# A change to a kernel

A Trainium2 kernel in raw Bass. Each change is traced through the code before it is run; then its result is given, and at the end why.

## The inputs

From the reference program:

~~~python
kernel_name = 'mk_xattn_seq_d2_seqx_r8_13e8ea'
~~~

The reference program's inputs, by name, type and shape:

~~~text
x: float32 [4, 256, 256]
ctx_2048: float32 [4, 512, 256]
mask_Bx1xSxS2_ff0: float32 [4, 1, 256, 512]
mask_BxS2_bf1: bool [4, 512]
L0_xattn_Wq: float32 [256, 256]
L0_xattn_bq: float32 [256]
L0_xattn_Wk: float32 [256, 64]
L0_xattn_bk: float32 [64]
L0_xattn_Wv: float32 [256, 64]
L0_xattn_bv: float32 [64]
L0_xattn_Wo: float32 [256, 256]
L0_xattn_bo: float32 [256]
L0_xattn_gamma: float32 [256]
L0_xattn_beta: float32 [256]
L1_xattn_ln1_w: float32 [256]
L1_xattn_ln1_b: float32 [256]
L1_xattn_q_w: float32 [256, 256]
L1_xattn_q_b: float32 [256]
L1_xattn_k_w: float32 [256, 256]
L1_xattn_k_b: float32 [256]
L1_xattn_v_w: float32 [256, 256]
L1_xattn_v_b: float32 [256]
L1_xattn_cproj_w: float32 [256, 256]
L1_xattn_cproj_b: float32 [256]
L1_xattn_ln2_w: float32 [256]
L1_xattn_ln2_b: float32 [256]
L1_xattn_fc_w: float32 [256, 1024]
L1_xattn_fc_b: float32 [1024]
L1_xattn_proj_w: float32 [1024, 256]
L1_xattn_proj_b: float32 [256]
~~~

## The kernel

This version passes the check below. Parts that the changes do not touch are left out, as marked.

~~~python
from contextlib import ExitStack
import numpy as np
import concourse.bass as bass
from concourse import mybir
ALU = mybir.AluOpType
ACT = mybir.ActivationFunctionType
AX = mybir.AxisListType
F32 = mybir.dt.float32
BF16 = mybir.dt.bfloat16
I32 = mybir.dt.int32
U8 = mybir.dt.uint8
B, LQ, LK, D = 4, 256, 512, 256
P = 128
QT, KT, C = LQ // P, LK // P, D // P
INNER = 4 * D
FT = INNER // P
HD = (8, 16)
NH = (32, 16)
NG = (8, 16)
KF = tuple(g * d for g, d in zip(NG, HD))
UH = 8
NU = tuple(h // UH for h in NH)
STEPS = 4
BANKS = 4
SR, TR = 3, 2
LAG = 8
PR = 3
VW = 32
Q_PART = (0, 0, 0, 1, 1, 2)
K_PART = (0, 1, 2, 0, 1, 0)
PAIRS = len(Q_PART)
PROD = tuple(PAIRS * d for d in HD)
M_ROW = 96
MASK_ROW = M_ROW + 3
HALVES, HALF = 2, 64
UG = NG[0] // HALVES
GH = NH[0] // NG[0]
H_ROWS = PROD[0]
HM_ROWS = PROD[0] + 3
BANK_ORDER = ((0, 2, 1, 3), (0, 1, 2, 3))
CS = 4
WIDE = UH * (LK + LQ)
SCALE = tuple(float(d) ** -0.5 for d in HD)
FAR = float(2.0 ** 127)
EPS = (1e-6, 1e-5, 1e-5)
UNITS = [(0, b, u) for b in range(B) for u in range(NU[0])] + [(1, b, u) for b in range(B) for u in range(NU[1])]
L1_FIRST = B * NU[0]
BATCH_STEPS = NU[0] * STEPS
ALL = len(UNITS) * STEPS
LB = LAG * BANKS
SLOTS = ALL * BANKS
UNIT_SLOTS = STEPS * BANKS
BATCH_SLOTS = BATCH_STEPS * BANKS
L1_SLOT = L1_FIRST * UNIT_SLOTS
PV_AT = 1
BURST_AT, BURST = 3, 3
WARM = 18
SPACING = 10
EV_AT = 2
EVACUATE = [(STEPS * n + STEPS - 1 + LAG + 1) * BANKS + EV_AT for n in range(len(UNITS))]
LAST_PV = EVACUATE[-1]
LN_AT = (2, 7, 10)
MAX_AT = 3
WRITE_AT = 6
PARTS = {"k0": 4, "q0": 4, "v": 2, "k1": 4, "q1": 4, "c0": 4, "a": 1, "y": 1, "w": 4, "f": 4, "p": 8, "m": 1, "o": 1, "flag": 1}
def parts_of(n):
    return PARTS[n] if n in PARTS else PARTS[n[:2]] if n[:2] in PARTS else PARTS[n[0]]
def schedule():
    used, pieces, order = {}, {}, []
    small = [(UNIT_SLOTS * (n + 1) + MAX_AT, "m", n) for n in range(len(UNITS))]
    small += [(EVACUATE[n] + 5, "o", n) for n in range(len(UNITS))]
    small.sort()
    large = [(n, b) for b in range(B) for n in ("k0", "q0", "v0", "v1", "v2", "v3", "k1_0", "k1_1")]
    for b in range(B):
# ... lines 75 to 80 left out
        used[op] = -1
    large = [op for op in large if op not in first]
    def ready(n, b):
        last = {0: (b + 1) * NU[0] - 1, 1: L1_FIRST + (b + 1) * NU[1] - 1}
        after = {"k0": lambda: [(("k1_1", b - 2), 14)] if b > 1 else [],
                 "q0": lambda: [(("q0", b - 1), 12)], "v": lambda: [(("k0", b), 0)], "k1": lambda: [(("k0", b), 0)],
                 "a0": lambda: [(("o", last[0]), 2)] + ([(("q1", b - 1), 0)] if b else []), "w0": lambda: [(("a0", b), 1)],
                 "y1": lambda: [(("w0", b), LN_AT[2] + (5 if b < B - 1 else 1))], "q1": lambda: [(("y1", b), 1)],
                 "a1": lambda: [(("o", last[1]), 2), (("f3", b - 1) if b else ("q1", B - 1), 0)], "w1": lambda: [(("a1", b), 1)],
                 "y2": lambda: [(("w1", b), LN_AT[0] + 3)], "f": lambda: [(("y2", b), 1)] + ([(("p1", b - 1), 0)] if b else []) + [((f"f{i}", b), 0) for i in range(int(n[1]))],
                 "p": lambda: [(("f3", b), 1)] + [((f"p{i}", b), 0) for i in range(int(n[1]))], "c0": lambda: []}
        key = n if n in after else n[:2] if n[:2] in after else n[0]
        at = {"k0": BATCH_SLOTS * (b - 1) + 4, "q0": BATCH_SLOTS * (b - 1) + 8, "v": BATCH_SLOTS * (b - 1) + 16,
              "k1": BATCH_SLOTS * b + 20, "c0": 40}.get(key, 0)
        for op, d in after[key]():
            if op not in used:
                return None
            at = max(at, used[op] + d)
        return at
    def due(n, b):
        key = n if n in ("k0", "q0", "c0") else n[:2] if n[:2] == "k1" else n[0]
        return {"k0": BATCH_SLOTS * b - 44, "q0": BATCH_SLOTS * b - 36, "v": BATCH_SLOTS * b + 16, "c0": 80,
                "k1": BATCH_SLOTS * b + 56 if b < B - 1 else L1_SLOT + 56}.get(key, (ready(n, b) or 0) + (2 if n[0] in "awy" else 16))
    bank_of, bank_free, last_bank, now = {}, [0, 0], (len(first) - 1) % 2, None
    for i, op in enumerate(first):
        bank_of[op] = i % 2
    def next_bank(busy):
        if busy is not None:
            return 1 - bank_of[busy]
        return last_bank if bank_free[last_bank] < bank_free[1 - last_bank] else 1 - last_bank
    def start(op, busy):
        nonlocal last_bank
        bank = next_bank(busy)
        bank_of[op], last_bank = bank, bank
        order.append(op)
    def finish(op, k):
        used[op] = k + 1
        bank_free[bank_of[op]] = k + 3
        n, b = op
        if n in ("f0", "f2") and k <= LAST_PV:
            bank_free[bank_of[op]] = SLOTS * 2
        if n in ("f1", "f3") and k <= LAST_PV:
            other = (f"f{int(n[1]) - 1}", b)
            used[other] = k + 1
            bank_free[bank_of[other]] = k + 3
    k, cut, held = 0, -SPACING, None
    while small or large or now:
        row = pieces.setdefault(k, [])
        while small and small[0][0] <= k and not held and (over or bank_free[next_bank(now and now[0])] <= k + 2):
            _, n, b = small.pop(0)
            start((n, b), now and now[0])
            row.append((n, b, 0))
            finish((n, b), k)
        over = k > LAST_PV
        if k < L1_SLOT + LB:
            credit = BURST - 1 * len(row) if k % BANKS == BURST_AT else 0
        else:
            credit = 1 if over else 0 if k % BANKS == PV_AT else 3
        while credit > 0:
            if now is None:
                can = [(due(*op), i, op) for i, op in enumerate(large) if ready(*op) is not None and ready(*op) <= k
                       and held in (None, op)
                       and (op[0][:2] not in ("k0", "q0", "k1", "q1") or k >= cut + SPACING)]
                if not can or bank_free[next_bank(None)] > k and not over:
                    break
# ... lines 146 to 152 left out
            credit -= 0 if over else 1
            if now[1] == parts_of(op[0]):
                finish(op, k)
                held = (f"f{int(op[0][1]) + 1}", op[1]) if op[0] in ("f0", "f2") and not over else None
                if op[0][:2] in ("k0", "q0", "k1", "q1"):
                    cut = k
                now = None
# ... lines 160 to 170 left out
OPS, PLACE, PIECES, END = schedule()
AT = {(n, b): t for t, n, b in OPS}
SPLITS = [(AT[n, b], n, b) for _, n, b in OPS if n in ("k0", "q0", "k1_0", "k1_1", "q1")]
SPLIT = {(n, b): i for i, (_, n, b) in enumerate(SPLITS)}
def split_at(i):
    at = SPLITS[i][0]
    return at if at < 0 else at + 1 if at % UNIT_SLOTS <= 6 else UNIT_SLOTS * -(-at // UNIT_SLOTS)
def write_at(i):
    return max(split_at(i) + WRITE_AT + 4 * (i > 0 and split_at(i) == split_at(i - 1)), SPLITS[i][0])
def halves(i):
    return C if SPLITS[i][1][0] == "q" else 1
def ops_at(t, names=None):
    return [(n, b) for s, n, b in OPS if s == t and (names is None or n in names)]
COL = {}
for _n, _w in (("bq0", C), ("bk0", 1), ("bv0", C), ("bq1", C), ("bk1", C), ("bv1", C), ("ln1w", C), ("ln1b", C),
               ("ln2w", C), ("ln2b", C), ("fcb", FT)):
    COL[_n] = (sum(w for _, w in COL.values()), _w)
NCOL = sum(w for _, w in COL.values())
ROW = {n: i for i, n in enumerate(("bo", "gamma", "beta", "cb", "pb"))}
def build(nc, xT, x, ctxT, mask, keymask, keymaskT, Wq0, Wk0, Wv, Wo0, Wq1, Wk1, Wc1, fcw, pjw, cols, rows, eye, out):
    with ExitStack() as ctx:
        def sb(name, shape, dt=F32):
            return ctx.enter_context(nc.sbuf_tensor(name, shape, dt))
        def sem(name):
            return ctx.enter_context(nc.semaphore(name))
# ... lines 196 to 206 left out
        col = sb("col", [P, NCOL])
# ... lines 208 to 211 left out
        c0 = sb("c0", [P, 2, D])
        halfm = sb("halfm", [P, QT])
# ... lines 214 to 225 left out
        pf = sb("pf", [P, PR, LK])
        parts = sb("parts", [P, PR, 3, LK], BF16)
# ... lines 228 to 247 left out
        ve = sb("ve", [P, 3, QT])
        rstd = sb("rstd", [P, 3, QT])
        g = sb("g", [P, FT, LQ])
        bvb = g[:, 0:2, :].rearrange("p l (c m) -> p l c m", c=C)
        y = sb("y", [P, QT, D])
        sc = [ctx.enter_context(nc.psum_tensor(f"sc{i}", [P, LK], F32)) for i in range(SR)]
        stb = [ctx.enter_context(nc.psum_tensor(f"st{i}", [P, LK], F32)) for i in range(TR)]
        outp = ctx.enter_context(nc.psum_tensor("outp", [P, LK], F32))
        misc = [ctx.enter_context(nc.psum_tensor(f"misc{i}", [P, LK], F32)) for i in range(2)]
        D_ROWS = (H_ROWS, MASK_ROW + 1)
        kd = tuple(nc.dram_tensor(f"kd{l}", [B, D_ROWS[l], NG[l], LK], BF16).ap() for l in range(2))
        qd = tuple(nc.dram_tensor(f"qd{l}", [B, D_ROWS[l], NH[l], LQ], BF16).ap() for l in range(2))
        def keys0(b):
            return stack0[:, b % 2, 0:UG * LK].rearrange("p (u k) -> p u k", u=UG)
        def queries0(b):
            return stack0[:, b % 2, UG * LK:WIDE].rearrange("p (h q) -> p h q", q=LQ)
        def slot1(n):
            return (n - L1_FIRST) % CS
        def queries1(n):
            s = slot1(n)
            if s < 2:
                return qs1[:, s]
            return stack0[:, s - 2, UH * LK:WIDE].rearrange("p (h t) -> p h t", h=UH)
        def keys1(n):
            s = slot1(n)
            if s < 2:
                return ks1[:, s]
            return stack0[:, s - 2, 0:UH * LK].rearrange("p (h t) -> p h t", h=UH)
        def half_rows(half, rows):
            return slice(half * HALF, half * HALF + rows)
        def score_place(k):
            layer = UNITS[k // (2 * UH)][0]
            c = k % (2 * UH)
            half = 1 - c % HALVES if layer == 0 else 0
            h, t = divmod(c // HALVES, QT) if layer == 0 else divmod(c, QT)
            return half, h, t
        W_COUNT = (3, 1, 1, 3, 1, 2, 1)
# ... lines 285 to 287 left out
        s_pinit = sem("pool_setup_step")
        s_kmr = sem("keymask_row_ready")
        s_dinit = sem("dve_setup_done")
        s_const = sem("consts_ready")
# ... lines 292 to 302 left out
        s_dve = sem("dve_step")
        s_wr = [sem(f"parts_written{i}") for i in range(PR)]
        s_rows = sem("constant_rows_written")
        s_st0 = [sem(f"stack0_in{i}") for i in range(2)]
        s_stu = sem("stack0_first_unit_in")
# ... lines 308 to 322 left out
        s_x1r = sem("x1_biased")
        s_h1r = sem("h1_biased")
        s_out = sem("out_written")
        def full(eng, n, b):
            bank, i = PLACE[n, b]
            eng.wait_ge(s_mf[bank], i + 1)
            return misc[bank]
        def take(eng, n, b):
            bank, i = PLACE[n, b]
            if i > 0:
                eng.wait_ge(s_me[bank], i)
            return misc[bank]
        def filled(ins, n, b):
            ins.then_inc(s_mf[PLACE[n, b][0]], 1)
        def freed(ins, n, b):
            return ins.then_inc(s_me[PLACE[n, b][0]], 1)
        def emptied(eng, b, *names):
            for n in names:
                bank, i = PLACE[n, b]
                eng.wait_ge(s_me[bank], i + 1)
        class Chain:
            def __init__(self, s):
                self.s, self.k = s, 0
            def link(self, eng, ins):
                ins.then_inc(self.s, 1)
                self.k += 1
                eng.wait_ge(self.s, self.k)
        def await_(eng, s, value):
            if value > 0:
                eng.wait_ge(s, value)
        def write_count(i):
            return sum(16 * PAIRS for k in range(i % PR, i + 1, PR))
        def stack0_count(b):
            return 16 * 2 * HALVES * (b // 2 + 1)
        def max_count(n):
            return sum(16 * HALVES if UNITS[k][0] == 0 else 16 for k in range(n % 2, n + 1, 2))
        norms = sorted([(AT["w0", b], 0, 0, b) for b in range(B)] + [(AT["w0", b] + LN_AT[1], 1, 1, b) for b in range(B)]
                       + [(AT["w1", b], 0, 2, b) for b in range(B)])
        NORM = {(i, b): k for k, (_, _, i, b) in enumerate(norms)}
        centred = sorted([(AT["w1", b] + LN_AT[0], 0, "y2", b) for b in range(B)]
                         + [(AT["w0", b] + LN_AT[2], 1, "y1", b) for b in range(B)])
        ZS = {(n, b): k for k, (_, _, n, b) in enumerate(centred)}
        FIRST = 2
        def parts_made(eng, i):
            if i < FIRST:
                eng.wait_ge(s_pt0, i + 1)
            else:
                eng.wait_ge(s_pt, i - FIRST + 1)
        def split(eng, chain, i):
            _, name, b = SPLITS[i]
            s, r = i % PR, KF[0] if name == "k0" else P
            emptied(eng, b, name)
            a, p3 = pf[0:r, s, :], parts[0:r, s]
            chain.link(eng, eng.tensor_tensor(a, a, p3[:, 0], ALU.subtract))
            chain.link(eng, eng.tensor_copy(p3[:, 1], a))
            eng.tensor_tensor(p3[:, 2], a, p3[:, 1], ALU.subtract).then_inc(s_pt0 if i < FIRST else s_pt, 1)
        def c1(n, c=0, rows=P):
            k = COL[n][0] + c
            return col[0:rows, k:k + 1]
        def rowb(n):
            return row[:, ROW[n]:ROW[n] + 1, :].to_broadcast([P, QT, D])
        block = ctx.enter_context(nc.Block())
        @block.sync
        def _(sp):
            def load_ctx(b):
                sp.dma_start(cxT[:, b % 2], ctxT[b:b + 1].rearrange("o (c p) k -> p (o c) k", p=P)).then_inc(s_ctx[b % 2], 16)
            def load_xT(b):
                sp.dma_start(xTs[:], xT[b:b + 1].rearrange("o (c p) q -> p (o c) q", p=P)).then_inc(s_xT, 16)
            def load_x(b):
                sp.dma_start(xs[:], x[b:b + 1].rearrange("o (t p) d -> p (o t) d", p=P)).then_inc(s_x, 16)
            def write(i):
                _, n, b = SPLITS[i]
                layer = int(n[1])
                d = HD[layer]
                if n[0] == "k":
                    dst, part_of, width = kd[layer], K_PART, LK
                    h0_, nh = (0, NG[0]) if layer == 0 else (int(n[-1]) * 8, 8)
                else:
                    dst, part_of, width = qd[layer], Q_PART, LQ
                    h0_, nh = 0, P // d
                parts_made(sp, i)
                for k in range(PAIRS):
                    n = nh * halves(i)
                    to = dst[b:b + 1, k * d:(k + 1) * d, h0_:h0_ + n, :].rearrange("o d (c h) t -> (o h) d c t", h=nh)
                    sp.dma_start(to, parts[0:nh * d, i % PR, part_of[k], :].rearrange("p (c t) -> p c t", t=width)
                                 ).then_inc(s_wr[i % PR], 16)
            def written(*names):
                for key in names:
                    i = SPLIT[key]
                    sp.wait_ge(s_wr[i % PR], write_count(i))
            def read0(b, u0, u1, s):
                written(("k0", b), ("q0", b))
                if b > 1:
                    sp.wait_ge(s_tf, (b - 1) * NU[0] * STEPS * BANKS)
                elif b == 0:
                    sp.wait_ge(s_dinit, 1)
                    sp.wait_ge(s_pinit, 3)
                for half in range(HALVES):
                    r, g = half_rows(half, H_ROWS), half * UG
                    sp.dma_start(keys0(b)[r, u0:u1, :], kd[0][b, :, g + u0:g + u1, :]).then_inc(s, 16)
                    sp.dma_start(queries0(b)[r, u0 * GH:u1 * GH, :],
                                 qd[0][b, :, (g + u0) * GH:(g + u1) * GH, :]).then_inc(s, 16)
            def read1(n):
                _, b, u = UNITS[n]
                if n == L1_FIRST:
                    sp.wait_ge(s_rows, 64)
                written((f"k1_{u}", b), ("q1", b))
                c = n - L1_FIRST
                if c >= CS:
                    sp.wait_ge(s_tf, (n - CS + 1) * STEPS * BANKS)
                elif c >= 2:
                    sp.wait_ge(s_tf, (B - 2 + c - 1) * BATCH_SLOTS)
                s, R = s_st1[slot1(n)], MASK_ROW + 1
                sp.dma_start(keys1(n)[0:R], kd[1][b:b + 1, 0:R, u * UH:(u + 1) * UH, :]
                             .rearrange("o r h t -> (o r) h t")).then_inc(s, 16)
                sp.dma_start(queries1(n)[0:R], qd[1][b:b + 1, 0:R, u * UH:(u + 1) * UH, :]
                             .rearrange("o r h t -> (o r) h t")).then_inc(s, 16)
            def max_rows(n):
                layer, b, u = UNITS[n]
                emptied(sp, n, "m")
                if layer == 1:
                    sp.wait_ge(s_sf, (n + 1) * STEPS * BANKS)
                    sp.dma_start(queries1(n)[M_ROW:M_ROW + 3], mrows[:, n % 2, :]).then_inc(s_mi[n % 2], 16)
                    return
                w = 3 * 2 * UH // HALVES
                for half in range(HALVES):
                    r = half * HALF + H_ROWS
                    sp.dma_start(queries0(b)[r:r + 3, u * GH:(u + 1) * GH, :],
                                 mrows[half * w:(half + 1) * w, n % 2, :]).then_inc(s_mi[n % 2], 16)
            def constant_rows():
                n1 = 3 * NG[1]
                sp.wait_ge(s_dinit, 1)
                sp.wait_ge(s_kmr, 1)
                sp.dma_start(kd[1][:, M_ROW:MASK_ROW].rearrange("b r h t -> (r h) b t"),
                             ones[0:n1].unsqueeze(1).to_broadcast([n1, B, LK])).then_inc(s_rows, 16)
                sp.dma_start(kd[1][:, MASK_ROW:MASK_ROW + 1].rearrange("b r h t -> b (r h) t"),
                             kmrow[:].unsqueeze(1).to_broadcast([B, NG[1], LK])).then_inc(s_rows, 16)
                sp.dma_start(qd[1][:, M_ROW:MASK_ROW].rearrange("b r h t -> (r h) b t"),
                             zeros[0:n1].unsqueeze(1).to_broadcast([n1, B, LQ])).then_inc(s_rows, 16)
                sp.dma_start(qd[1][:, MASK_ROW:MASK_ROW + 1].rearrange("b r h t -> (r h) b t"),
                             ones[0:NH[1], 0:LQ].unsqueeze(1).to_broadcast([NH[1], B, LQ])).then_inc(s_rows, 16)
            def read1_at(n):
                _, b, u = UNITS[n]
                c = n - L1_FIRST
                used = n - CS + 1 if c >= CS else (B - 2 + c - 1) * NU[0] if c >= 2 else 0
                made = max(write_at(SPLIT[key, b]) for key in ("q1", f"k1_{u}"))
                return max(used * UNIT_SLOTS + LB if used else 0, made + 8 + 2 * u)
            def read0_at(b):
                free = (b - 1) * BATCH_SLOTS + LB if b > 1 else 0
                return max(free, write_at(SPLIT["q0", b]) + 8)
            def load(i, tile, src):
                sp.dma_start(tile[:], src).then_inc(s_w[i], 16)
# ... lines 475 to 477 left out
            sp.wait_ge(s_w[0], 16 * W_COUNT[0])
            sp.dma_start(mk, mask.rearrange("b (t p) k -> p (b t) k", p=P)).then_inc(s_mask, 16)
            load(2, wk1, Wk1.rearrange("(c p) n -> p c n", p=P))
            load_ctx(1)
            for i in range(FIRST):
                write(i)
            read0(0, 0, 1, s_stu)
            read0(0, 1, UG, s_st0[0])
            full(sp, "q0", 0)
            load_xT(1)
            load(3, wo0, Wo0.rearrange("(c p) n -> p c n", p=P))
            load(3, wc1, Wc1.rearrange("(c p) n -> p c n", p=P))
# ... lines 490 to 495 left out
            for k in range(END + 1):
# ... lines 497 to 523 left out
                if k == L1_SLOT + LB:
                    sp.wait_ge(s_tf, L1_SLOT)
                    sp.dma_start(wfc, fcw.rearrange("(c p) n -> p c n", p=P)).then_inc(s_w[5], 16)
                    sp.dma_start(wpj, pjw.rearrange("(c p) n -> p c n", p=P)).then_inc(s_w[5], 16)
            sp.wait_ge(s_out, 16 * QT * B)
        @block.gpsimd
        def _(pool):
# ... lines 531 to 538 left out
            for l, n in enumerate(("bq0", "bq1")):
                k = COL[n][0]
                last = pool.tensor_scalar(colq[:, l, :], col[:, k:k + C], SCALE[l], None, ALU.mult)
            last.then_inc(s_const, 1)
            def masks():
                pool.wait_ge(s_km, 32)
                setup.link(pool, pool.tensor_scalar(kmcol[:], kmcol8[:], FAR, -FAR, ALU.mult, ALU.add))
                pool.tensor_scalar(kmrow[:], kmrow8[:], FAR, -FAR, ALU.mult,
                                   ALU.add).then_inc(s_kmr, 1)
                pool.wait_ge(s_kmr, 1)
            def biases():
                for l, n in enumerate(("bv0", "bv1")):
                    for c in range(C):
                        last = pool.tensor_copy(bvb[:, l, c, :], c1(n, c).to_broadcast([P, P]))
                last.then_inc(s_const, 1)
            def split_maxima(n):
                layer, s = UNITS[n][0], n % 2
                pool.wait_ge(s_sr, (n + 1) * STEPS * BANKS)
                if n > 1:
                    emptied(pool, n - 2, "m")
                hs = HALVES if layer == 0 else 1
                p3 = mparts[:, s, :].rearrange("p (s i c) -> p i s c", s=hs, i=3)
                m, a = (t[:, s, :].rearrange("p (s c) -> p s c", s=hs) for t in (mx, mres))
                chain.link(pool, pool.tensor_copy(p3[:, 0], m))
                chain.link(pool, pool.tensor_tensor(a, m, p3[:, 0], ALU.subtract))
                chain.link(pool, pool.tensor_copy(p3[:, 1], a))
                pool.tensor_tensor(p3[:, 2], a, p3[:, 1], ALU.subtract).then_inc(s_mp, 1)
            def inv_std(b, i):
                pool.wait_ge(s_mv, NORM[i, b] + 1)
                chain.link(pool, pool.tensor_scalar(ve[:, i, :], mv[:, i, :, 1], EPS[i], None, ALU.add))
                pool.tensor_tensor(rstd[:, i, :], ve[:, i, :], halfm[:], ALU.pow).then_inc(s_rs, 1)
            def add_bias(b):
                emptied(pool, 0, "c0")
                pool.wait_ge(s_x, 16 * (b + 1))
                pool.tensor_tensor(xr[:], xs[:], c0[:, 0:1, :].to_broadcast([P, QT, D]), ALU.add).then_inc(s_xr, 1)
            def clamp(b):
                t = slice(b * QT, (b + 1) * QT)
                pool.tensor_scalar(mk[:, t], mk[:, t], -FAR, FAR, ALU.max, ALU.min).then_inc(s_mkc, 1)
# ... lines 577 to 614 left out
        def _(dve):
# ... lines 616 to 620 left out
            def find_mask():
                dve.wait_ge(s_mask, 16)
                dve.tensor_reduce(mabs[:], mk, AX.XY, ALU.max, apply_absolute_value=True).then_inc(s_fl, 1)
                m = full(dve, "flag", 0)
                freed(dve.tensor_reduce(flag[:], m[0:1, 0:P], AX.X, ALU.max), "flag", 0)
            def biases():
                m = full(dve, "c0", 0)
                for l, n in enumerate(("bo", "cb")):
                    ins = dve.tensor_tensor(c0[:, l, :], m[:, l * D:(l + 1) * D], row[:, ROW[n], :], ALU.add)
                freed(ins, "c0", 0)
            def maxima(k):
                n = k // (2 * UH)
                half, h, t = score_place(k)
                c = half * UH + h * QT + t
                if k % (2 * UH) == 0 and n > 1:
                    dve.wait_ge(s_mp, n - 1)
                dve.wait_ge(s_sf, k + 1)
                dve.tensor_reduce(mx[:, n % 2, c:c + 1], sc[k % SR][:], AX.X, ALU.max,
                                  negate=True).then_inc(s_sr, 1)
# ... lines 640 to 660 left out
            def moments(b, i, src):
                for t in range(QT):
                    ins = dve.bn_stats(st6[:, t, :], src[:, t, :])
                chain.link(dve, ins)
                for t in range(QT):
                    ins = dve.bn_aggr(mv[:, i, t, :], st6[:, t, :])
                ins.then_inc(s_mv, 1)
            def centre(b, i, src):
                dve.wait_ge(s_rs, NORM[i, b] + 1)
                for t in range(QT):
                    ins = dve.tensor_scalar(z[:, t, :], src[:, t, :], mv[:, i, t, 0:1], rstd[:, i, t:t + 1],
                                            ALU.subtract, ALU.mult)
                return ins
            def flat(a):
                return a.rearrange("p t d -> p (t d)")
            for i in range(FIRST):
                split(dve, chain, i)
            for t in range(-1, END):
                if 0 <= t < ALL * BANKS:
                    maxima(t)
                for n, b in ops_at(t):
# ... lines 682 to 687 left out
                    if n == "w0":
                        m = full(dve, n, b)
                        dve.wait_ge(s_xr, b + 1)
                        await_(dve, s_x1r, b)
                        freed(dve.tensor_tensor(flat(h0[:]), m[:], flat(xr[:]), ALU.add), n, b)
                        emptied(dve, b, n)
                        moments(b, 0, h0)
                    if n == "w1":
                        m = full(dve, n, b)
                        dve.wait_ge(s_x1r, B)
                        await_(dve, s_h1r, b)
                        freed(dve.tensor_tensor(flat(h1[:]), m[:], flat(res[:, b]), ALU.add), n, b)
                        emptied(dve, b, n)
                        moments(b, 2, h1)
                    if n[0] == "p":
                        m = full(dve, n, b)
                        q = int(n[1])
                        dve.wait_ge(s_h1r, b + 1)
                        await_(dve, s_out, 16 * QT * b)
                        freed(dve.tensor_tensor(y[:, q, :], m[:, 0:D], res[:, b, q, :], ALU.add), n, b)
                for n, b in ops_at(t - LN_AT[0], ("w0", "w1")):
                    if n == "w0":
                        if b > 0:
                            full(dve, "y1", b - 1)
# ... lines 712 to 721 left out
        def _(act):
            def load(i, tile, src):
                act.dma_start(tile[:], src).then_inc(s_w[i], 16)
            act.dma_start(wk0[:, 0:C * KF[0]].rearrange("p (c n) -> p c n", c=C),
                          Wk0.rearrange("(c p) n -> p c n", p=P)).then_inc(s_w[6], 16)
# ... lines 727 to 732 left out
            def exp(k):
                s, x = k // BANKS, k % BANKS
                layer, b, _ = UNITS[s // STEPS]
                kt, j = s % STEPS, BANK_ORDER[layer][x]
                act.wait_ge(s_tf, k + 1)
                if x == 0:
                    await_(act, s_pv, s - 2)
                bias = kmcol[:, b * KT + kt:b * KT + kt + 1] if layer else 0.0
                act.activation(pt[:, s % 3, j, :], stb[k % TR][:], ACT.Exp, bias=bias).then_inc(s_ex, 1)
            def evacuate(n):
                act.wait_ge(s_pv, (n + 1) * STEPS)
                if n > 1:
                    full(act, "o", n - 2)
                act.copy(oT[:, n % 2, :], outp[:]).then_inc(s_oe, 1)
            def take_values(b, t):
                m = full(act, f"v{t}", b)
                act.copy(vs[0][:, b, t, :, 0:HD[0]], m[:, 0:KF[0]].rearrange("p (g d) -> p g d", d=HD[0]))
                ins = act.copy(vs[1][:, b, t, :, 0:HD[1]],
                               m[:, KF[0]:KF[0] + KF[1]].rearrange("p (g d) -> p g d", d=HD[1]))
                freed(ins, f"v{t}", b)
            def project(name, b):
                m = full(act, name, b)
                i = SPLIT[name, b]
                s = i % PR
                r = KF[0] if name == "k0" else P
                if i >= PR:
                    parts_made(act, i - PR)
                    act.wait_ge(s_wr[s], write_count(i - PR))
                for to in (parts[0:r, s, 0, :], pf[0:r, s, :]):
                    if name[0] == "q":
                        l = int(name[1])
                        for c in range(C):
                            ins = act.activation(to[:, c * LQ:(c + 1) * LQ], m[:, c * LQ:(c + 1) * LQ], ACT.Identity,
                                                 bias=colq[:, l, c:c + 1], scale=SCALE[l])
                    else:
                        bias = c1("bk0", rows=r) if name == "k0" else c1("bk1", int(name[-1]))
                        ins = act.activation(to, m[0:r, :], ACT.Identity, bias=bias)
                freed(ins, name, b)
            def take_maxima(n):
                m = full(act, "m", n)[0:3 * 2 * UH, 0:P // 2].bitcast(BF16)
                s = n % 2
                if n > 1:
                    act.wait_ge(s_mi[s], max_count(n - 2))
                freed(act.copy(mrows[:, s, :], m), "m", n)
            def norm_affine(n, b, ln):
                m = full(act, n, b)
                for c in range(C):
                    ins = act.activation(fT[:, c, :], m[:, c * LQ:(c + 1) * LQ], ACT.Identity, bias=c1(ln + "b", c),
                                         scale=c1(ln + "w", c))
                freed(ins, n, b)
            act.wait_ge(s_const, 1)
            for t in range(-1, END):
                if t == (L1_FIRST * STEPS + LAG) * BANKS:
                    act.wait_ge(s_kmr, 1)
                if 0 <= t - LAG * BANKS < ALL * BANKS:
                    exp(t - LAG * BANKS)
                if t in EVACUATE:
                    evacuate(EVACUATE.index(t))
                for n, b in ops_at(t):
                    if (n, b) in SPLIT:
                        project(n, b)
                    if n[0] == "v":
                        take_values(b, int(n[1]))
                    if n == "m":
                        take_maxima(b)
                    if n in ("a0", "a1"):
                        m = full(act, n, b)
# ... lines 800 to 804 left out
                    if n[0] == "f" and n != "flag":
                        m = full(act, n, b)
                        i = int(n[1])
                        for k in range(2):
                            ins = act.activation(g[:, 2 * i + k, :], m[:, k * LQ:(k + 1) * LQ], ACT.Gelu_apprx_tanh,
                                                 bias=c1("fcb", 2 * i + k))
                        freed(ins, n, b)
        @block.tensor
        def _(pe):
            def scores(s, i, add_mask):
                n = s // STEPS
                layer, b, u = UNITS[n]
                if s % STEPS == 0 and i == 0:
                    if layer == 1:
                        pe.wait_ge(s_st1[slot1(n)], 32 * ((n - L1_FIRST) // CS + 1))
                    elif n == 0:
                        pe.wait_ge(s_stu, stack0_count(0))
                    elif n == 1 or u == 0:
                        pe.wait_ge(s_st0[b % 2], stack0_count(b))
                k = s * BANKS + i
                half, h, t = score_place(k)
                await_(pe, s_sr, k - SR + 1)
                more = add_mask and layer == 0
                if layer == 0:
                    r = half_rows(half, H_ROWS)
                    left, right = queries0(b)[r, u * GH + h, t * P:(t + 1) * P], keys0(b)[r, u, :]
                else:
                    r = slice(0, MASK_ROW + 1)
                    left, right = queries1(n)[r, h, t * P:(t + 1) * P], keys1(n)[r, h, :]
                ins = pe.matmul(sc[k % SR][:], left, right, start=True, stop=not more)
                if more:
                    ins = pe.matmul(sc[k % SR][:], ident[:], mk[:, b * QT + t, :], start=False, stop=True)
                ins.then_inc(s_sf, 1)
# ... lines 838 to 888 left out
            def turn(m, src):
                for c in range(C):
                    for t in range(QT):
                        ins = pe.transpose(m[:, c * LQ + t * P:c * LQ + (t + 1) * P], src[:, t, c * P:(c + 1) * P], ident[:])
                return ins
            def to_model(m, w, a):
                t, c = divmod(a, C)
                return pe.matmul(m[:, t * D:(t + 1) * D], fT[:, c, t * P:(t + 1) * P], w[:, c, :],
                                 start=c == 0, stop=c == C - 1)
            def queries(m, w, src, a):
                o, c = divmod(a, C)
                return pe.matmul(m[:, o * LQ:(o + 1) * LQ], w[:, c, o * P:(o + 1) * P], src[:, c, :],
                                 start=c == 0, stop=c == C - 1)
            def keys(m, w, b, a):
                h, c = divmod(a, C)
                h = slice(h * LQ, (h + 1) * LQ)
                return pe.matmul(m[:, h], w(c), cxT[:, b % 2, c, h], start=c == 0, stop=c == C - 1)
            def dense(n, b, a):
# ... lines 907 to 977 left out
                                    start=c == 0, stop=c == C - 1)
                else:
                    t = int(n[1])
                    if a == 0:
                        emptied(pe, b, *(f"f{i}" for i in range(FT // 2)))
                    ins = pe.matmul(m[:, 0:D], g[:, a, t * P:(t + 1) * P], wpj[:, a, :], start=a == 0, stop=a == FT - 1)
                if a == parts_of(n) - 1:
                    filled(ins, n, b)
            def attention(add_mask):
                for k in range(END):
                    t, i = k // BANKS, k % BANKS
                    if add_mask and k < L1_SLOT and k % BATCH_SLOTS == 0:
                        pe.wait_ge(s_mkc, k // BATCH_SLOTS + 1)
                    if t < ALL:
                        scores(t, i, add_mask)
# ... lines 993 to 1009 left out
def kernel(**inputs):
# ... lines 1011 to 1015 left out
    def columns(v):
        return v.reshape(-1, P).T
# ... lines 1018 to 1038 left out
    args = [nc.dram_tensor(f"in_{n}", v.shape, mybir.dt.from_np(v.dtype), kind="ExternalInput").ap()
            for n, v in arrays.items()]
    out = nc.dram_tensor("out", (B, LQ, D), F32, kind="ExternalOutput").ap()
# ... lines 1042 to 1045 left out
~~~

## The check

Each version is built for the chip and then run in the instruction-level simulator with its race detector on. The run must end, and the outputs must be finite and agree with the reference within bounds. A version can fail by a data race, a semaphore race, a deadlock, NaN or inf, wrong values, a read of memory that it has not written, or a refusal by the build. The simulator fills memory that was never written with NaN and refuses most reads of bytes that still belong to an earlier tile. The race detector takes semaphore waits and drains, with what follows from them, as order. Queue order serves between TensorE's matmuls and transposes, except in the row-tile case below; on another engine it does not order a compute instruction's write after an earlier compute instruction's read, whatever the distance. It also counts as data races, when nothing orders them, two engines on one PSUM bank and 32-partition quadrant, reads included; two matmuls from different row tiles of one tiling mode into one bank and quadrant; and two Pool instructions in which different Q7 cores both read or both write the same 16 partitions, the cores being counted from each operand's start partition. A wait on an engine's compute instruction covers its earlier compute instructions. Most reads of SBUF or PSUM bytes last written under another tensor's name are refused, padding included.

## Change 1, to the kernel above

~~~diff
--- before.py
+++ after.py
@@ -43,6 +43,8 @@
 SCALE = tuple(float(d) ** -0.5 for d in HD)
 FAR = float(2.0 ** 127)
 EPS = (1e-6, 1e-5, 1e-5)
+GELU_CUBE = 0.044715
+GELU_SCALE = 8.0 * GELU_CUBE * float(np.sqrt(2.0 / np.pi))
 UNITS = [(0, b, u) for b in range(B) for u in range(NU[0])] + [(1, b, u) for b in range(B) for u in range(NU[1])]
 L1_FIRST = B * NU[0]
 BATCH_STEPS = NU[0] * STEPS
@@ -55,11 +57,12 @@
 PV_AT = 1
 BURST_AT, BURST = 3, 3
 WARM = 18
-SPACING = 10
+SPACING = 6
 EV_AT = 2
 EVACUATE = [(STEPS * n + STEPS - 1 + LAG + 1) * BANKS + EV_AT for n in range(len(UNITS))]
 LAST_PV = EVACUATE[-1]
 LN_AT = (2, 7, 10)
+GELU_AT = (2, 3)
 MAX_AT = 3
 WRITE_AT = 6
 PARTS = {"k0": 4, "q0": 4, "v": 2, "k1": 4, "q1": 4, "c0": 4, "a": 1, "y": 1, "w": 4, "f": 4, "p": 8, "m": 1, "o": 1, "flag": 1}
@@ -68,7 +71,7 @@
 def schedule():
     used, pieces, order = {}, {}, []
     small = [(UNIT_SLOTS * (n + 1) + MAX_AT, "m", n) for n in range(len(UNITS))]
-    small += [(EVACUATE[n] + 5, "o", n) for n in range(len(UNITS))]
+    small += [(EVACUATE[n] + 3, "o", n) for n in range(len(UNITS))]
     small.sort()
     large = [(n, b) for b in range(B) for n in ("k0", "q0", "v0", "v1", "v2", "v3", "k1_0", "k1_1")]
     for b in range(B):
@@ -82,16 +85,16 @@
     large = [op for op in large if op not in first]
     def ready(n, b):
         last = {0: (b + 1) * NU[0] - 1, 1: L1_FIRST + (b + 1) * NU[1] - 1}
-        after = {"k0": lambda: [(("k1_1", b - 2), 14)] if b > 1 else [],
-                 "q0": lambda: [(("q0", b - 1), 12)], "v": lambda: [(("k0", b), 0)], "k1": lambda: [(("k0", b), 0)],
+        after = {"k0": lambda: [(("k1_1", b - 2), 10)] if b > 1 else [],
+                 "q0": lambda: [(("k0", b), 0), (("q0", b - 1), 12)], "v": lambda: [(("k0", b), 0)], "k1": lambda: [(("k0", b), 0)],
                  "a0": lambda: [(("o", last[0]), 2)] + ([(("q1", b - 1), 0)] if b else []), "w0": lambda: [(("a0", b), 1)],
                  "y1": lambda: [(("w0", b), LN_AT[2] + (5 if b < B - 1 else 1))], "q1": lambda: [(("y1", b), 1)],
                  "a1": lambda: [(("o", last[1]), 2), (("f3", b - 1) if b else ("q1", B - 1), 0)], "w1": lambda: [(("a1", b), 1)],
                  "y2": lambda: [(("w1", b), LN_AT[0] + 3)], "f": lambda: [(("y2", b), 1)] + ([(("p1", b - 1), 0)] if b else []) + [((f"f{i}", b), 0) for i in range(int(n[1]))],
-                 "p": lambda: [(("f3", b), 1)] + [((f"p{i}", b), 0) for i in range(int(n[1]))], "c0": lambda: []}
+                 "p": lambda: [(("f3", b), 1 if b == B - 1 else GELU_AT[1] + 1)] + [((f"p{i}", b), 0) for i in range(int(n[1]))], "c0": lambda: []}
         key = n if n in after else n[:2] if n[:2] in after else n[0]
-        at = {"k0": BATCH_SLOTS * (b - 1) + 4, "q0": BATCH_SLOTS * (b - 1) + 8, "v": BATCH_SLOTS * (b - 1) + 16,
-              "k1": BATCH_SLOTS * b + 20, "c0": 40}.get(key, 0)
+        w = BATCH_SLOTS * (b - 1)
+        at = {"k0": w + 2, "q0": w + 10, "v": w + 16, "k1": w + 26 + 16 * (n == "k1_1") if b else 4, "c0": 40}.get(key, 0)
         for op, d in after[key]():
             if op not in used:
                 return None
@@ -99,8 +102,9 @@
         return at
     def due(n, b):
         key = n if n in ("k0", "q0", "c0") else n[:2] if n[:2] == "k1" else n[0]
-        return {"k0": BATCH_SLOTS * b - 44, "q0": BATCH_SLOTS * b - 36, "v": BATCH_SLOTS * b + 16, "c0": 80,
-                "k1": BATCH_SLOTS * b + 56 if b < B - 1 else L1_SLOT + 56}.get(key, (ready(n, b) or 0) + (2 if n[0] in "awy" else 16))
+        w = BATCH_SLOTS * (b - 1)
+        return {"k0": w + 4, "q0": w + 16, "v": w + BATCH_SLOTS + 16, "c0": 80,
+                "k1": w + 36 + 16 * (n == "k1_1") if b else 40}.get(key, (ready(n, b) or 0) + (2 if n[0] in "awy" else 16))
     bank_of, bank_free, last_bank, now = {}, [0, 0], (len(first) - 1) % 2, None
     for i, op in enumerate(first):
         bank_of[op] = i % 2
@@ -114,19 +118,12 @@
         bank_of[op], last_bank = bank, bank
         order.append(op)
     def finish(op, k):
-        used[op] = k + 1
-        bank_free[bank_of[op]] = k + 3
-        n, b = op
-        if n in ("f0", "f2") and k <= LAST_PV:
-            bank_free[bank_of[op]] = SLOTS * 2
-        if n in ("f1", "f3") and k <= LAST_PV:
-            other = (f"f{int(n[1]) - 1}", b)
-            used[other] = k + 1
-            bank_free[bank_of[other]] = k + 3
-    k, cut, held = 0, -SPACING, None
+        used[op] = k + 1 + (done == k)
+        bank_free[bank_of[op]] = used[op] + 2
+    k, cut, done = 0, -SPACING, None
     while small or large or now:
         row = pieces.setdefault(k, [])
-        while small and small[0][0] <= k and not held and (over or bank_free[next_bank(now and now[0])] <= k + 2):
+        while small and small[0][0] <= k and (over or bank_free[next_bank(now and now[0])] <= k + 2):
             _, n, b = small.pop(0)
             start((n, b), now and now[0])
             row.append((n, b, 0))
@@ -135,11 +132,10 @@
         if k < L1_SLOT + LB:
             credit = BURST - 1 * len(row) if k % BANKS == BURST_AT else 0
         else:
-            credit = 1 if over else 0 if k % BANKS == PV_AT else 3
+            credit = 1 if over else 0 if k % BANKS == PV_AT else 4
         while credit > 0:
             if now is None:
                 can = [(due(*op), i, op) for i, op in enumerate(large) if ready(*op) is not None and ready(*op) <= k
-                       and held in (None, op)
                        and (op[0][:2] not in ("k0", "q0", "k1", "q1") or k >= cut + SPACING)]
                 if not can or bank_free[next_bank(None)] > k and not over:
                     break
@@ -153,7 +149,7 @@
             credit -= 0 if over else 1
             if now[1] == parts_of(op[0]):
                 finish(op, k)
-                held = (f"f{int(op[0][1]) + 1}", op[1]) if op[0] in ("f0", "f2") and not over else None
+                done = k
                 if op[0][:2] in ("k0", "q0", "k1", "q1"):
                     cut = k
                 now = None
@@ -248,6 +244,9 @@
         ve = sb("ve", [P, 3, QT])
         rstd = sb("rstd", [P, 3, QT])
         g = sb("g", [P, FT, LQ])
+        u = sb("u", [P, 2, 2 * LQ])
+        fcbh = sb("fcbh", [P, FT])
+        early = sb("early", [P, 1])
         bvb = g[:, 0:2, :].rearrange("p l (c m) -> p l c m", c=C)
         y = sb("y", [P, QT, D])
         sc = [ctx.enter_context(nc.psum_tensor(f"sc{i}", [P, LK], F32)) for i in range(SR)]
@@ -323,6 +322,15 @@
         s_x1r = sem("x1_biased")
         s_h1r = sem("h1_biased")
         s_out = sem("out_written")
+        s_hi = sem("first_high_parts_ready")
+        s_gu = sem("gelu_cubic_ready")
+        s_gt = sem("gelu_tanh_ready")
+        s_g = sem("gelu_ready")
+        FC = tuple(f"f{i}" for i in range(FT // 2))
+        def gelus(n, b):
+            return b * len(FC) + int(n[1]) + 1
+        def gelu_pair(i):
+            return g[:, 2 * i:2 * i + 2, :].rearrange("p k q -> p (k q)")
         def full(eng, n, b):
             bank, i = PLACE[n, b]
             eng.wait_ge(s_mf[bank], i + 1)
@@ -376,6 +384,27 @@
             chain.link(eng, eng.tensor_tensor(a, a, p3[:, 0], ALU.subtract))
             chain.link(eng, eng.tensor_copy(p3[:, 1], a))
             eng.tensor_tensor(p3[:, 2], a, p3[:, 1], ALU.subtract).then_inc(s_pt0 if i < FIRST else s_pt, 1)
+        def write_pairs(eng, i, pairs):
+            _, n, b = SPLITS[i]
+            layer = int(n[1])
+            d = HD[layer]
+            if n[0] == "k":
+                dst, part_of, width = kd[layer], K_PART, LK
+                h0_, nh = (0, NG[0]) if layer == 0 else (int(n[-1]) * 8, 8)
+            else:
+                dst, part_of, width = qd[layer], Q_PART, LQ
+                h0_, nh = 0, P // d
+            n = nh * halves(i)
+            for k in pairs:
+                to = dst[b:b + 1, k * d:(k + 1) * d, h0_:h0_ + n, :].rearrange("o d (c h) t -> (o h) d c t", h=nh)
+                eng.dma_start(to, parts[0:nh * d, i % PR, part_of[k], :].rearrange("p (c t) -> p c t", t=width)
+                              ).then_inc(s_wr[i % PR], 16)
+        def written(eng, *names):
+            for key in names:
+                i = SPLIT[key]
+                eng.wait_ge(s_wr[i % PR], write_count(i))
+        HIGH = tuple(tuple(k for k in range(PAIRS) if part[k] == 0) for part in (K_PART, Q_PART))
+        LOW = tuple(tuple(k for k in range(PAIRS) if part[k] != 0) for part in (K_PART, Q_PART))
         def c1(n, c=0, rows=P):
             k = COL[n][0] + c
             return col[0:rows, k:k + 1]
@@ -391,27 +420,10 @@
             def load_x(b):
                 sp.dma_start(xs[:], x[b:b + 1].rearrange("o (t p) d -> p (o t) d", p=P)).then_inc(s_x, 16)
             def write(i):
-                _, n, b = SPLITS[i]
-                layer = int(n[1])
-                d = HD[layer]
-                if n[0] == "k":
-                    dst, part_of, width = kd[layer], K_PART, LK
-                    h0_, nh = (0, NG[0]) if layer == 0 else (int(n[-1]) * 8, 8)
-                else:
-                    dst, part_of, width = qd[layer], Q_PART, LQ
-                    h0_, nh = 0, P // d
                 parts_made(sp, i)
-                for k in range(PAIRS):
-                    n = nh * halves(i)
-                    to = dst[b:b + 1, k * d:(k + 1) * d, h0_:h0_ + n, :].rearrange("o d (c h) t -> (o h) d c t", h=nh)
-                    sp.dma_start(to, parts[0:nh * d, i % PR, part_of[k], :].rearrange("p (c t) -> p c t", t=width)
-                                 ).then_inc(s_wr[i % PR], 16)
-            def written(*names):
-                for key in names:
-                    i = SPLIT[key]
-                    sp.wait_ge(s_wr[i % PR], write_count(i))
+                write_pairs(sp, i, range(PAIRS))
             def read0(b, u0, u1, s):
-                written(("k0", b), ("q0", b))
+                written(sp, ("k0", b), ("q0", b))
                 if b > 1:
                     sp.wait_ge(s_tf, (b - 1) * NU[0] * STEPS * BANKS)
                 elif b == 0:
@@ -420,13 +432,14 @@
                 for half in range(HALVES):
                     r, g = half_rows(half, H_ROWS), half * UG
                     sp.dma_start(keys0(b)[r, u0:u1, :], kd[0][b, :, g + u0:g + u1, :]).then_inc(s, 16)
-                    sp.dma_start(queries0(b)[r, u0 * GH:u1 * GH, :],
-                                 qd[0][b, :, (g + u0) * GH:(g + u1) * GH, :]).then_inc(s, 16)
+                    if not (b == 0 and u0 == 0):
+                        sp.dma_start(queries0(b)[r, u0 * GH:u1 * GH, :],
+                                     qd[0][b, :, (g + u0) * GH:(g + u1) * GH, :]).then_inc(s, 16)
             def read1(n):
                 _, b, u = UNITS[n]
                 if n == L1_FIRST:
                     sp.wait_ge(s_rows, 64)
-                written((f"k1_{u}", b), ("q1", b))
+                written(sp, (f"k1_{u}", b), ("q1", b))
                 c = n - L1_FIRST
                 if c >= CS:
                     sp.wait_ge(s_tf, (n - CS + 1) * STEPS * BANKS)
@@ -478,11 +491,14 @@
             sp.wait_ge(s_w[0], 16 * W_COUNT[0])
             sp.dma_start(mk, mask.rearrange("b (t p) k -> p (b t) k", p=P)).then_inc(s_mask, 16)
             load(2, wk1, Wk1.rearrange("(c p) n -> p c n", p=P))
-            load_ctx(1)
             for i in range(FIRST):
-                write(i)
+                sp.wait_ge(s_hi, i + 1)
+                write_pairs(sp, i, HIGH[i])
+            parts_made(sp, 0)
+            write_pairs(sp, 0, LOW[0])
             read0(0, 0, 1, s_stu)
             read0(0, 1, UG, s_st0[0])
+            load_ctx(1)
             full(sp, "q0", 0)
             load_xT(1)
             load(3, wo0, Wo0.rearrange("(c p) n -> p c n", p=P))
@@ -539,7 +555,8 @@
             for l, n in enumerate(("bq0", "bq1")):
                 k = COL[n][0]
                 last = pool.tensor_scalar(colq[:, l, :], col[:, k:k + C], SCALE[l], None, ALU.mult)
-            last.then_inc(s_const, 1)
+            k = COL["fcb"][0]
+            pool.tensor_scalar(fcbh[:], col[:, k:k + FT], 0.5, None, ALU.mult).then_inc(s_const, 1)
             def masks():
                 pool.wait_ge(s_km, 32)
                 setup.link(pool, pool.tensor_scalar(kmcol[:], kmcol8[:], FAR, -FAR, ALU.mult, ALU.add))
@@ -705,6 +722,20 @@
                         dve.wait_ge(s_h1r, b + 1)
                         await_(dve, s_out, 16 * QT * b)
                         freed(dve.tensor_tensor(y[:, q, :], m[:, 0:D], res[:, b, q, :], ALU.add), n, b)
+                for n, b in ops_at(t, FC):
+                    if b < B - 1:
+                        i = int(n[1])
+                        x, w = gelu_pair(i), u[:, i % 2, :]
+                        await_(dve, s_g, gelus(n, b) - 2)
+                        emptied(dve, b, n)
+                        chain.link(dve, dve.tensor_tensor(w, x, x, ALU.mult))
+                        dve.scalar_tensor_tensor(w, w, 1.0 / (4.0 * GELU_CUBE), x, ALU.add, ALU.mult).then_inc(s_gu, 1)
+                for n, b in ops_at(t - GELU_AT[1], FC):
+                    if b < B - 1:
+                        i = int(n[1])
+                        x, w = gelu_pair(i), u[:, i % 2, :]
+                        dve.wait_ge(s_gt, gelus(n, b))
+                        dve.scalar_tensor_tensor(x, w, 1.0, x, ALU.add, ALU.mult).then_inc(s_g, 1)
                 for n, b in ops_at(t - LN_AT[0], ("w0", "w1")):
                     if n == "w0":
                         if b > 0:
@@ -758,7 +789,7 @@
                 if i >= PR:
                     parts_made(act, i - PR)
                     act.wait_ge(s_wr[s], write_count(i - PR))
-                for to in (parts[0:r, s, 0, :], pf[0:r, s, :]):
+                for high, to in ((True, parts[0:r, s, 0, :]), (False, pf[0:r, s, :])):
                     if name[0] == "q":
                         l = int(name[1])
                         for c in range(C):
@@ -767,6 +798,8 @@
                     else:
                         bias = c1("bk0", rows=r) if name == "k0" else c1("bk1", int(name[-1]))
                         ins = act.activation(to, m[0:r, :], ACT.Identity, bias=bias)
+                    if high and i < FIRST:
+                        ins.then_inc(s_hi, 1)
                 freed(ins, name, b)
             def take_maxima(n):
                 m = full(act, "m", n)[0:3 * 2 * UH, 0:P // 2].bitcast(BF16)
@@ -780,6 +813,8 @@
                     ins = act.activation(fT[:, c, :], m[:, c * LQ:(c + 1) * LQ], ACT.Identity, bias=c1(ln + "b", c),
                                          scale=c1(ln + "w", c))
                 freed(ins, n, b)
+            act.wait_ge(s_pinit, 2)
+            act.activation(early[:], halfm[:, 0:1], ACT.Exp)
             act.wait_ge(s_const, 1)
             for t in range(-1, END):
                 if t == (L1_FIRST * STEPS + LAG) * BANKS:
@@ -793,6 +828,15 @@
                         project(n, b)
                     if n[0] == "v":
                         take_values(b, int(n[1]))
+                    if (n, b) == ("v1", 0):
+                        parts_made(act, 1)
+                        write_pairs(act, 1, LOW[1])
+                    if (n, b) == ("v3", 0):
+                        written(act, ("k0", 0), ("q0", 0))
+                        for half in range(HALVES):
+                            g0 = half * UG * GH
+                            act.dma_start(queries0(0)[half_rows(half, H_ROWS), 0:GH, :],
+                                          qd[0][0, :, g0:g0 + GH, :]).then_inc(s_stu, 16)
                     if n == "m":
                         take_maxima(b)
                     if n in ("a0", "a1"):
@@ -806,9 +850,17 @@
                         m = full(act, n, b)
                         i = int(n[1])
                         for k in range(2):
-                            ins = act.activation(g[:, 2 * i + k, :], m[:, k * LQ:(k + 1) * LQ], ACT.Gelu_apprx_tanh,
-                                                 bias=c1("fcb", 2 * i + k))
+                            o, x = g[:, 2 * i + k, :], m[:, k * LQ:(k + 1) * LQ]
+                            if b == B - 1:
+                                ins = act.activation(o, x, ACT.Gelu_apprx_tanh, bias=c1("fcb", 2 * i + k))
+                            else:
+                                ins = act.activation(o, x, ACT.Identity, bias=fcbh[:, 2 * i + k:2 * i + k + 1], scale=0.5)
                         freed(ins, n, b)
+                for n, b in ops_at(t - GELU_AT[0], FC):
+                    if b < B - 1:
+                        i = int(n[1])
+                        act.wait_ge(s_gu, gelus(n, b))
+                        act.activation(u[:, i % 2, :], u[:, i % 2, :], ACT.Tanh, scale=GELU_SCALE).then_inc(s_gt, 1)
         @block.tensor
         def _(pe):
             def scores(s, i, add_mask):
@@ -978,8 +1030,10 @@
                                     start=c == 0, stop=c == C - 1)
                 else:
                     t = int(n[1])
-                    if a == 0:
-                        emptied(pe, b, *(f"f{i}" for i in range(FT // 2)))
+                    if a == 0 and b < B - 1:
+                        pe.wait_ge(s_g, (b + 1) * len(FC))
+                    elif a == 0:
+                        emptied(pe, b, *FC)
                     ins = pe.matmul(m[:, 0:D], g[:, a, t * P:(t + 1) * P], wpj[:, a, :], start=a == 0, stop=a == FT - 1)
                 if a == parts_of(n) - 1:
                     filled(ins, n, b)
~~~

### Trace

1. Hunks in order.
- Constants: `GELU_CUBE`, `GELU_SCALE`, `SPACING` 10→6, `GELU_AT = (2, 3)`.
- `schedule`: "o" at `EVACUATE[n] + 3`; new ready and due slots for k0, q0, k1 and p; the f-pair `held` rule removed; `finish` adds `(done == k)`; late credit 3→4.
- New tiles `u` [P,2,512], `fcbh`, `early`; semaphores `s_hi`, `s_gu`, `s_gt`, `s_g`.
- `write_pairs` and `written` become shared; HIGH/LOW pairs.
- SP: batch-0 high parts first, `load_ctx(1)` later, first-unit query reads dropped.
- Pool: `fcbh`, `s_const` moved onto it.
- DVE: two gelu stages.
- ACT: `s_hi`, early Exp, LOW[1] writes at v1, query reads at v3, Identity and Tanh for f.
- PE: p waits `s_g`.

2. Gelu algebra. ACT writes h = 0.5·x + 0.5·fcb, half of the biased value z. DVE forms w = (h² + 1/(4a))·h. With scale 8ac, the tanh argument is c(2h + 8a·h³) = c(z + a·z³). The last operation gives (tanh + 1)·h, which is the tanh form of gelu. The algebra is exact.

3. Gelu hazards. `emptied(dve, b, n)` waits for ACT's Identity. `chain.link` orders h² before the in-place `scalar_tensor_tensor`; its `s_gu` releases Tanh, and `s_gt` releases the final write to `g`. That write follows DVE's own earlier reads through `s_gu`→Tanh→`s_gt`. Slot reuse is `await_(dve, s_g, gelus(n, b) - 2)`: for f0 of batch 1 the value is 5−2=3, the f2 of batch 0, which held slot 0. For f1 it is 4, slot 1. The counts of `s_gu`, `s_gt` and `s_g` are raised in order by one engine each. Two SBUF inputs both start at partition 0, and `u` and `g` are written before they are read.

4. Can DVE wait for its own unissued instruction? The first stage of f_i runs at t_i, before the final stage block of that same iteration. The final stage of f_{i-2} is issued at t_{i-2}+3. So t_i ≥ t_{i-2}+4 is required, while banks free only 3 slots after a finish. A spacing of 3 would deadlock, so the schedule must be run.

5. Layer 1, counting modulo 16 from an "o". `EVACUATE[n] + 3 = 16n + 53`, so o is at 5; m is at 3. The step takes AT as `used`, consistent with `used[op] = -1` and SPLITS with `at < 0`, although the line building OPS is left out.
- o at 5, used 6. a1 ready 8, runs at 8, used 9. w1 ready 10, four parts at 10, used 11. y2 ready 11+5=16, runs at 16 (bank X free 19), used 17. f0 ready 18, runs at 18 on Y, used 19, Y free 21.
- k=19: m takes X, free 22; f1 would need Y (21), so it breaks. k=20: breaks. k=21: o takes Y (free 24), credit 0.
- k=22: f1 on X, used 23, X free 25. k=24: f2 on Y, used 25. k=25: credit 0. k=26: f3 on X, used 27.
Differences: f2−f0 = 6, f3−f1 = 4. The final stage of f1 is issued at iteration 26, before f3's wait at 27. The bound holds, with no room for f3.

6. Is that phase the same for each batch? p0 becomes ready at 27+4=31 and runs at 31 and 32; p1 runs at 34 and 35. The next o is at 37, and its bank (free 38) passes the `k + 2` test; a1 follows at 40, the same phase as 8. For batch 0, a1 also needs q1 of batch 3: o of unit 15 at 293, then a0, w0, y1 and q1 near 312, before a1 at 328. For b=2 all f end before `LAST_PV`. Other large work is finished by then. The deadlock suspicion closes on `bank_free` plus the m/o slots and the credit rule.

7. p and `s_g`. PE at k=31 waits for `(b + 1) * 4`, raised by DVE iteration 30. That iteration needs score 30, already issued by PE, and ACT's Tanh of iteration 29. No circle. The next batch's write of `g` follows `full` on f, whose matmuls come after p1 on PE's ordered matmul stream; the Trainium skill's TensorE page states that matmuls start and complete in program order.

8. First writes. HIGH[0] = (0,3,5), LOW[0] = (1,2,4); HIGH[1] = (0,1,2), LOW[1] = (3,4,5). Each `s_wr` still receives 96 = `write_count`, awaited only in full. The DMA page of the Trainium skill says a part count tells nothing about which bytes landed; here the full count covers both queues. HIGH needs only part 0, and `s_hi` is on the last high activation. Splits read part 0 but never write it. LOW waits `parts_made`. Slot reuse waits for `s_wr` in `project`.

9. `s_stu`: SP posts two key DMAs (32), ACT two query DMAs (32), and PE waits 64. Slices: `half * UG * GH` equals `(g + u0) * GH` at u0 = 0. Rows 0–47 of each half are disjoint from the maxima rows.

10. Does ACT reach v1 and v3 before PE blocks on `s_stu`? That needs v0–v3 of batch 0 in `first`. The lines defining `first` are left out, so this cannot be settled from print; nothing printed places them later. Given it, DVE's initial splits precede its loop and need only k0 and q0 freed, so ACT and SP both proceed.

11. ACT's query DMA lacks SP's `s_dinit` and `s_pinit` 3 waits. `parts_made(act, 1)` waits for a DVE instruction after DVE setup. `s_const` ≥ 1 covers Pool's earlier instructions; Pool's printed setup link in `masks` has its call left out. The order is likely but rests partly on lines 531–538, as does `halfm` behind `s_pinit` 2.

12. `fcbh` holds FT columns of `col`; moving `s_const` onto it still covers `colq`, being later on Pool. The local `x` in the ACT body would matter only if left-out ACT loads used input `x`; the printed x load is on SP.

13. Splits at spacing 6: finishes at 7 and 14 both split at 16, with writes at 22 and 26 by `write_at`. Reuse three splits later is at least 18 slots on, beyond those writes. `q0` now requires `k0`, so the order SP assumes stays. `load_ctx(1)` follows `read0`, whose waits need only step 10's prologue. `u` adds 4 KiB; the space total cannot be formed.

14. Weighing: the riskiest new access is the reuse of `u`, closed by `await_(dve, s_g, gelus(n, b) - 2)`, with the schedule giving exactly the 4 slots it needs. Remaining doubt is the left-out prologue and setup, where a deadlock would be met first. A pass is forecast.

Verdict before the run: it passes the check (chance of passing: 73 in 100).

### Result

The version passed the check. It also gave the right result on a Trainium2 chip.

## Why change 1 passed

A near version failed with a data race:

~~~text
RaceCondition: Single-core race (core 0)
WRITE(u) without proper synchronization with prior op READ(u) which is DVE instruction #485, but this WRITE is only synchronized with DVE instructions through #482.
Prior Instruction I-1791 : DVE TensorScalarPtr wait:S[gelu_tanh_ready]>=2 out=[dt.float32@g_set+512:[[2048, 128], [1, 512]]] in=[dt.float32@u_set+512:[[1024, 128], [1, 512]], 1, dt.float32@g_set+512:[[2048, 128], [1, 512]]] op0=AluOpType.add reverse0=False op1=AluOpType.mult reverse1=False apply_transpose=False is_tensor_scalar_addr=False is_scalar_tensor_tensor=True is_tensor_tensor_scan=False negate_second_output=False  update:S[gelu_ready]++1
[cut]
~~~

From that version to this one:

~~~diff
--- before.py
+++ after.py
@@ -727,4 +727,5 @@
                         i = int(n[1])
                         x, w = gelu_pair(i), u[:, i % 2, :]
+                        await_(dve, s_g, gelus(n, b) - 2)
                         emptied(dve, b, n)
                         chain.link(dve, dve.tensor_tensor(w, x, x, ALU.mult))
~~~

The easiest place to break is the two-slot reuse of `u`. In DVE's first gelu stage, `dve.tensor_tensor(w, x, x, ALU.mult)` overwrites `u[:, i % 2, :]`, which DVE's final stage for the operation two earlier reads. Both are DVE compute instructions, and the check's rule is that queue order outside TensorE does not order a compute instruction's write after an earlier compute instruction's read.

The line that orders them is `await_(dve, s_g, gelus(n, b) - 2)`. `s_g` is raised by that reading instruction. For f3 of batch 0 the wait is for 2, the count f1's final stage raises; for f0 of batch 1 it is 3, raised by f2 of batch 0.

The near version lacks only this line. Its message names I-1791, reading `u_set+512` after `gelu_tanh_ready` reaches 2 and updating `gelu_ready`: f1's final stage in batch 0, slot 1. The unsynchronized write is likely f3's square.

The wait must also not block its own release, since a first stage precedes the final stage in one iteration. With `GELU_AT[1]` of 3, same-slot operations must lie at least 4 apart; the printed `bank_free` and credit rules, with the m/o slots, give 6 and 4 in step 5's recount. The passing run settles the check; the chip result is reported separately.

The trace in hindsight. The forecast was right. Step 3 decided it: it named the `s_g` wait and recounted its values, and the near run confirms that line is needed. It did not state the DVE write-after-read rule. Steps 4 and 5 recount correctly: f1 at 22, f3 at 26, final stage at 26 against a wait at 27.

Step 13 is false in "finishes at 7 and 14": before slot 288 credit exists only where `k % BANKS == BURST_AT`, so no large operation can finish at 14 there; its conclusion is unaffected by the result.

Step 10 rested on the left-out `first`, step 11 on left-out Pool lines, and step 5 on the unprinted building of OPS. The pass settles those doubts for the check.

To carry over. When a change adds a double-buffered scratch tile that one non-TensorE engine both reads and later overwrites, look for a semaphore wait that covers the reader (on it or on a later compute instruction of that engine, or following from other waits) or a drain before the overwrite, and check by the schedule that an awaited instruction is issued earlier.
